# A change to a kernel

A Trainium2 kernel in raw Bass. Each change is traced through the code before it is run; then its result is given, and at the end why.

## The inputs

The reference program's inputs, by name, type and shape:

~~~text
x: float32 [3125, 128]
src: int32 [53125]
dst: int32 [53125]
L0_gnn_W: float32 [128, 128]
L0_gnn_b: float32 [128]
L0_gnn_gamma: float32 [128]
L0_gnn_beta: float32 [128]
L1_gnn_gcn_w: float32 [128, 128]
L1_gnn_gcn_b: float32 [128]
L1_gnn_gat_w: float32 [128, 256]
L1_gnn_att_src: float32 [2, 128]
L1_gnn_att_dst: float32 [2, 128]
L1_gnn_gat_b: float32 [128]
L1_gnn_ln_gamma: float32 [128]
L1_gnn_ln_beta: float32 [128]
L2_gnn_W: float32 [5, 256, 256]
L2_gnn_w_ih: float32 [768, 256]
L2_gnn_w_hh: float32 [768, 256]
L2_gnn_b_ih: float32 [768]
L2_gnn_b_hh: float32 [768]
L2_gnn_l0_w: float32 [256, 384]
L2_gnn_l0_b: float32 [256]
L2_gnn_l1_w: float32 [128, 256]
L2_gnn_l1_b: float32 [128]
L3_gnn_W_map: float32 [128, 128]
L3_gnn_b_map: float32 [128]
L3_gnn_W1: float32 [128, 64]
L3_gnn_att_src1: float32 [8, 8]
L3_gnn_att_dst1: float32 [8, 8]
L3_gnn_b1: float32 [64]
L3_gnn_W2: float32 [64, 128]
L3_gnn_att_src2: float32 [1, 128]
L3_gnn_att_dst2: float32 [1, 128]
L3_gnn_b2: float32 [128]
~~~

## The kernel

This version passes the check below. Parts that the changes do not touch are left out, as marked.

~~~python
from contextlib import ExitStack
import numpy as np
import concourse.bass as bass
from concourse import mybir
F32 = mybir.dt.float32
BF16 = mybir.dt.bfloat16
I32 = mybir.dt.int32
F16 = mybir.dt.float16
F32R = mybir.dt.float32r
ALU = mybir.AluOpType
ACT = mybir.ActivationFunctionType
AX = mybir.AxisListType
P = 128
# ... lines 14 to 16 left out
NT = -(-N // P)
# ... lines 18 to 24 left out
REAL = ET + NT - 1
KJ = 7
KP = 64
STEPS = KP * KJ
HEADS = 8
ROWS = 64 + HEADS
SUMS = ROWS + HEADS + 1
EG = 4
# ... lines 33 to 44 stand in the diff
EPS = 1e-5
S2 = 256
LAYERS = 5
W = 16
NW = 196
ND = NW * W
ROW = NT * W
# ... lines 52 to 57 left out
HRING = 8
# ... lines 59 to 71 left out
NGC = 8
GCN_TILES = (2, 3, 3, 3, 3, 3, 4, 4)
# ... lines 74 to 86 left out
class Chain:
    def __init__(self, nc, name):
        self.nc, self.name = nc, name
        self.done = nc.alloc_semaphore(name + "_done")
        self.landed = nc.alloc_semaphore(name + "_landed")
        self.fetched = nc.alloc_semaphore(name + "_fetched")
# ... lines 93 to 154 left out
def grid(ap, at, rows, width, pitch=EPR):
# ... lines 156 to 162 left out
class EdgeTables:
    def __init__(self, k, st, ps):
        nc = k.nc
        self.k, self.ps = k, ps
        sb = lambda name, shape, dt=F32: k.sb("tables_" + name, shape, dt, st)
# ... lines 168 to 184 left out
        self.add_f, self.over = sb("add_f", [1, STEPS]), sb("over", [1, 4, STEPS])
        self.tail = sb("tail", [P, 1])
        (self.drawn, self.loaded, self.made, self.stored, self.counted, self.fetched, self.kept, self.turned, self.taken,
         self.placed, self.ended) = (
            nc.alloc_semaphore("tables_" + n) for n in (
# ... lines 190 to 219 left out
    def vector_rows(self, e):
        k, ps, made = self.k, self.ps, self.made
# ... lines 222 to 243 left out
        e.tensor_scalar(self.tile_i[0:KP, :], ps[0:KP, 7, 480:480 + KJ], -1.0, None, ALU.add).then_inc(made, 1)
        e.tensor_scalar(self.tile_c[:], ps[0:KP, 7, 480:480 + KJ], -1.0, None, ALU.add)
        e.scalar_tensor_tensor(self.win_r[:], ps[0:1, 7, 0:STEPS], -1.0, self.step_row[0:1, :], ALU.mult, ALU.add).then_inc(made, 1)
        e.wait_ge(made, 8)
        e.tensor_tensor(self.win_c[:], self.step_c[:], self.tile_c[:], ALU.subtract)
        e.tensor_scalar(self.add_f[:], self.win_r[:], float(SUMS), float(SUMS), ALU.mult, ALU.add)
        e.tensor_scalar(k.tab_r[:], self.win_r[:], 3.0 * HEADS, 3.0 * HEADS, ALU.mult, ALU.add).then_inc(made, 1)
        e.wait_ge(made, 9)
        e.tensor_scalar(self.win128[:], self.win_c[:], float(P), None, ALU.mult).then_inc(made, 1)
        for b in range(4):
            inst = e.tensor_scalar(self.over[:, b, :], self.win_r[:], 6.0 * (b + 1) - 1.0, 512.0 - 6 * SUMS, ALU.is_ge, ALU.mult)
        inst.then_inc(self.placed, 1)
# ... lines 256 to 264 stand in the diff
        part = lambda n: self.rows[0:KP, :, n * P:(n + 1) * P]
        e.wait_ge(made, 10)
        e.wait_ge(self.fetched, 16 * KJ)
        for j in range(KJ):
            inst = e.tensor_scalar(self.place_r[:, j, :], self.rows[0:KP, j, P:2 * P], self.win128[:, j:j + 1], None, ALU.subtract)
        e.tensor_scalar(self.sf[:], part(0), -float(NSRC), None, ALU.add)
        e.tensor_tensor(self.bf[:], part(1), self.win128[:].unsqueeze(2).to_broadcast([KP, KJ, P]), ALU.subtract).then_inc(made, 1)
# ... lines 272 to 277 left out
        e.tensor_tensor(self.last_r[:], part(3), self.valid_r[:], ALU.mult).then_inc(made, 1)
        e.wait_ge(made, 14)
        e.tensor_scalar(k.cut[:, 0], self.start_r[:], -BIG, None, ALU.mult)
        e.tensor_scalar(k.cut[:, 1], self.last_r[:], -BIG, None, ALU.mult).then_inc(made, 1)
# ... lines 282 to 285 left out
        e.tensor_copy(self.any8[:], self.any_f[:].unsqueeze(3).to_broadcast([KP, 2, KJ, 8])).then_inc(made, 1)
    def vector_steps(self, e):
        k, ps = self.k, self.ps
# ... lines 289 to 298 left out
        for at in (slice(KP - 1, CHUNK_AT[-2], KP), slice(CHUNK_AT[-1] - 1, CHUNK_AT[-1])):
            e.scalar_tensor_tensor(k.last[:, at], k.valid[:, at], self.tail[:, 0:1], k.last[:, at], ALU.mult, ALU.max)
    def scalar_steps(self, e):
        k, ps = self.k, self.ps
# ... lines 303 to 307 left out
        ps = self.ps
# ... lines 309 to 316 left out
    def tensor_turn(self, e):
        ps, ident = self.ps, self.k.ident
# ... lines 319 to 327 left out
class SpansNorm:
    TILES = 21
    BIAS, STAT, MERGE, SPREAD, ROOT, INVERSE, SCALE = 3, 4, 15, 18, 20, 22, 24
    def __init__(self, k, st, rows):
        self.gamma, self.beta, self.bias = rows
        self.stats, self.both = k.sb("norm_stats", [P, NT, 6], F32, st), k.sb("norm_both", [P, NT, 2], F32, st)
# ... lines 334 to 337 left out
        self.steps, self.eased, self.added = (k.nc.alloc_semaphore("ends_" + n) for n in ("steps", "eased", "added"))
# ... lines 339 to 390 left out
class Kernel:
# ... lines 392 to 395 left out
    def name(self, what):
        self.count += 1
        return f"{what}_{self.count}"
    def sb(self, what, shape, dt=F32, stack=None, side=None):
        return (stack or self.stack).enter_context(self.nc.sbuf_tensor(self.name(what), shape, dt, side=side))
    def far(self, what, shape, dt=F32, stack=None):
        return self.sb(what, shape, dt, stack, "right")
    def dram(self, what, shape, dt=F32):
        return self.nc.dram_tensor(self.name(what), shape, dt, kind="Internal").ap()
    def psum(self, stack, shape=(P, 8, 512)):
        return stack.enter_context(self.nc.psum_tensor(self.name("psum"), list(shape), F32))
    def constants(self):
        sb = self.sb
        self.ident = sb("ident", [P, P])
        self.iota = sb("iota", [P, P])
        self.pidx = sb("pidx", [P, 1])
        self.ones = sb("ones", [P, P])
# ... lines 413 to 417 left out
        self.begun, self.begins = self.nc.alloc_semaphore("begun"), 0
# ... lines 419 to 439 left out
    def edge_places(self):
        self.row_2 = self.far("b2", [P, D])
        self.w_all2 = self.far("w2", [64, D + 2])
        self.w2, self.wa2 = self.w_all2[:, 0:D], self.w_all2[:, D:D + 2].rearrange("p (a h) -> p a h", a=2)
        self.edge_stack = ExitStack()
        far = lambda *a: self.far(*a, stack=self.edge_stack)
        self.edge_table = self.dram("edge_table", [NP, ROWS])
        self.edge_hx, self.edge_ad = far("edge_hx", [P, NT, ROWS]), far("edge_ad", [P, NT, HEADS])
# ... lines 448 to 453 stand in the diff
        self.last = far("last", [P, STEPS])
        self.cut = far("cut", [KP, 2, KJ, P], BF16)
        self.rows_start = far("rows_start", [8, STEPS])
        self.rows_last = far("rows_last", [8, STEPS])
    def adjacency(self, h, own, parts, norms, cols, ident_h, loaded):
        nc = self.nc
        self.adj = self.dram("adj", [P, NW, ROW], F16)
        st = ExitStack()
        keyt, lowt = self.sb("keyt", [P, BP], F32, st), self.sb("lowt", [P, LP], F16, st)
        route_r, until_r = self.sb("route_r", [1, LP], I32, st), self.sb("until_r", [1, NW], I32, st)
        node = self.sb("node", [P, NT], F32, st)
        tile_i, before = self.sb("node_tile", [P, NT], I32, st), self.sb("node_before", [P, NT], F32, st)
# ... lines 466 to 468 left out
        ps = self.psum(st)
# ... lines 470 to 482 left out
    def adjacency_tables(self, ps, keyt, lowt, route_r, until_r, iota_hot, iota_low, nodes, norm, fold, h, norms, first_w):
        nc = self.nc
        st = ExitStack()
        sb = lambda *a: self.sb(*a, stack=st)
# ... lines 487 to 502 left out
        (loaded, stored, fetched, counted, made, turned, taken, walls) = (nc.alloc_semaphore("pairs_" + n) for n in (
            "loaded", "stored", "fetched", "counted", "made", "turned", "taken", "walls"))
        drawn, nodes_in = nc.alloc_semaphore("pairs_drawn"), nc.alloc_semaphore("nodes_in")
        node, node_tile, before, dst_rows = nodes
# ... lines 507 to 512 left out
        stats, both = sb("first_stats", [P, NT, 6]), sb("first_both", [P, NT, 2])
        numbered, spread, compared, tiled, normed, rooted, listed = (nc.alloc_semaphore("nodes_" + n) for n in (
            "numbered", "spread", "compared", "tiled", "normed", "rooted", "listed"))
        flat = ps[:].rearrange("p b n -> p (b n)")
# ... lines 517 to 668 left out
    def adjacency_counts(self, ps, keyt, lowt, route_r, until_r, iota_hot, iota_low, nodes, norm, fold, h, first_w, own,
                         parts, norms, cols, ident_h, loaded):
        nc = self.nc
        st = ExitStack()
        hot = self.sb("count_hot", [P, HRING, ROW], F16, st)
# ... lines 674 to 676 left out
        blank, hots, made, evicted, freed = (nc.alloc_semaphore("counts_" + n) for n in (
# ... lines 678 to 680 left out
        flat = ps[:].rearrange("p b n -> p (b n)")
        node, node_tile, before, dst_rows = nodes
# ... lines 683 to 685 left out
        until, after = self.sb("node_until", [P, NT], F32, st), self.sb("node_after", [P, NT], F32, st)
        step_on = self.sb("node_step_on", [P, 2, P], F32, st)
        deg, root = self.sb("node_degree", [P, NT], F32, st), self.sb("node_root", [P, NT], F32, st)
        brought, under, summed, ended, moved, degree = (nc.alloc_semaphore("degree_" + n) for n in (
# ... lines 690 to 698 left out
        folds, kept = nc.alloc_semaphore("fold_made"), nc.alloc_semaphore("fold_kept")
# ... lines 700 to 709 left out
        with nc.Block() as block:
# ... lines 711 to 738 left out
            def _(e):
                def degrees(at):
# ... lines 741 to 768 left out
                    elif at > 2 * rounds + 6:
                        n, part = divmod(at - 2 * rounds - 7, 3)
# ... lines 771 to 900 left out
    def gcn_spans(self):
        ends = [P * sum(GCN_TILES[:c]) for c in range(NGC + 1)]
        spans = [(lo, min(ND, hi)) for lo, hi in zip(ends, ends[1:])]
        return spans, [[(t, min(P, hi - t * P)) for t in range(lo // P, -(-hi // P))] for lo, hi in spans]
    def gcn_first(self, parts, norms, x1, batch, load, cols, stream, ident_h, loaded, ahead):
        nc = self.nc
        st = ExitStack()
        ps = self.psum(st)
# ... lines 909 to 913 left out
        widened, streamed, taken, own_in, seen, normed, rooted, given, also = (
            nc.alloc_semaphore("first_" + n) for n in (
# ... lines 916 to 1002 left out
    def gcn_second(self, parts, out, ht, rows, weights, cols, stream, loaded, mixed, batch, first_stats, w1, ident_h, spent):
        nc = self.nc
        st = ExitStack()
        bias, gamma, beta = rows
        ps = self.psum(st)
        sums = self.sb("gcn_sums", [P, 2, GC], F32, st)
        stats, both = self.sb("gcn_stats", [P, NT, 6], F32, st), self.sb("gcn_both", [P, NT, 2], F32, st)
        scale, shift = self.sb("gcn_scale", [P, NT], F32, st), self.sb("gcn_shift", [P, NT], F32, st)
        widened, streamed, near, far, summed, turned, own_in, begun, steps, rooted, eased, back, kept = (
            nc.alloc_semaphore("second_" + n) for n in (
                "widened", "streamed", "near", "far", "summed", "turned", "own_in", "begun", "steps", "rooted", "eased", "back", "kept"))
        brought, laid, added, merged, roots, scaled, rows_v, rows_a, faced, featured, produced = (
            nc.alloc_semaphore("entry_" + n) for n in (
# ... lines 1016 to 1295 left out
        (low, _, _), (high, _, _) = self.lanes
        low.run(high, *others)
    def to_features(self, ps, h, ht, width=D):
        flat = ps[:].rearrange("p b n -> p (b n)")
# ... lines 1300 to 1311 left out
    def layer_norm(self, st, x, d, gamma=None, beta=None, taken=None):
        stats = taken if taken is not None else self.sb("stats", [P, NT, 6], F32, st)
        both = self.sb("mean_var", [P, NT, 2], F32, st)
# ... lines 1315 to 1344 left out
    def row(self, name, st, parts=P):
# ... lines 1346 to 1368 left out
    def edge_attend(self, finish, spare_g, spare_t):
        c = self.c
        st = ExitStack()
        table, hx, ad = self.edge_table, self.edge_hx, self.edge_ad
        high = self.sb("edge_high", [P, 2, NT, HEADS], F32, st)
        tab = self.sb("edge_tab", [P, NT, 3, HEADS], BF16, st)
        ps = self.psum(st)
# ... lines 1376 to 1386 left out
    def edge_chunks(self, ps, table, acc, ad, high, tab, spare_g, spare_t):
        nc = self.nc
        st = ExitStack()
        floor, minus, out_r, tab_r = self.floor, self.minus, self.out_r, self.tab_r
        begun = nc.alloc_semaphore("edge_begun")
        end, groups = len(CHUNKS) - 1, REAL // EG
        tiles = KP // SROWS
        free_g = spare_g[:].rearrange("p t w -> p (t w)")
        masked, logit, top = (free_g[:, n * KP * HEADS:(n + 1) * KP * HEADS].rearrange("p (s h) -> p s h", h=HEADS) for n in range(3))
        part = spare_t[:, 0:NT * SUMS].rearrange("p (t w) -> p t w", w=SUMS)
        fwd, bwd = (spare_t[:, NP - (n + 1) * tiles * P:NP - n * tiles * P].rearrange("p (i q) -> p i q", q=P) for n in range(2))
        rows = self.sb("edge_rows", [P, 2, KP, SUMS], F32, st)
        hot = self.sb("edge_hot", [P, KP, P], F32, st)
# ... lines 1400 to 1404 left out
        one = self.sb("edge_one", [P, RING, EG * P], F16, st)
        cut = self.sb("edge_cut", [P, 2, KJ, tiles, P], BF16, st)
        carry = self.sb("edge_carry", [HEADS, 2 * (KP + 2)], F32, st)
        chosen = self.sb("edge_chosen", [P, 2, tiles, SROWS], F32, st)
        carried = self.sb("edge_carried", [P, 2, tiles], F32, st)
        spread_rows = self.sb("edge_spread_rows", [KP, KP, HEADS], BF16, st)
        of_head = self.sb("edge_of_head", [P, HEADS], F32, st)
# ... lines 1412 to 1425 stand in the diff
        src_in = [nc.alloc_semaphore(f"edge_src_in{b}") for b in range(2)]
        flat = ps[:].rearrange("p b n -> p (b n)")
        by_line = ps[:, 5, :].rearrange("p (i q) -> p i q", i=tiles)
# ... lines 1429 to 1438 stand in the diff
        due = [min(groups, 60 + 10 * c) for c in range(end + 1)]
        assert all(EG * due[c] >= first_step[c] + size[c] for c in range(end + 1))
        assert all(-(-n // PART) == KP // PART for n in size)
        share = KP // PART
        share_of = lambda c, q: range(q * PART, min(size[c], (q + 1) * PART))
        half = KP // 2
        side = [c % 2 for c in range(end + 1)]
        row = lambda c: rows[:, side[c], 0:size[c], :]
        arrival = side
        landed = [16 * sum(by_pool[k] for k in range(c + 1) if arrival[k] == arrival[c]) for c in range(end + 1)]
        steps = lambda c: slice(first_step[c], first_step[c] + size[c])
# ... lines 1450 to 1455 left out
        pieces = [(way, i, lo, min(KJ, lo + 4)) for way in range(2) for i in range(tiles) for lo in range(0, KJ, 4)]
        with nc.Block() as block:
# ... lines 1458 to 1487 left out
            def _(e):
# ... lines 1489 to 1498 left out
                def find(share):
                    for m, lo, hi in share:
                        if lo == 0:
                            e.wait_ge(src_in[m % 2], 16 * (m // 2) + 16)
                        for t in range(lo, hi):
                            n = m * NT + t
                            if n >= RING:
                                e.wait_ge(pulled, n - RING + 1)
                            e.tensor_scalar(one[:, n % RING, :], src_wide[:, m % 2, :], self.tile_ids[:, t:t + 1], None,
                                            ALU.is_equal).then_inc(ones, 1)
                def draw(m):
                    c, s = batches[m]
                    e.wait_ge(pulled, (m + 1) * NT)
                    if c >= 2:
                        e.wait_ge(summed, share * (c - 1))
                    for j in range(2):
# ... lines 1515 to 1542 stand in the diff
                e.memset(carry[:], -BIG)
                e.memset(zero[:], 0.0)
                e.tensor_copy(tab[:, :, 0, :], ad[:])
                e.tensor_tensor(high[:, 0], ad[:], acc[:, :, 64:72], ALU.add).then_inc(begun, 1)
                e.wait_ge(split, 2)
                e.tensor_tensor(part[:, :, 0:ROWS], part[:, :, 0:ROWS], parts[:, :, 1, :], ALU.subtract).then_inc(begun, 1)
                e.wait_ge(begun, 2)
                e.memset(acc[:, :, 64:72], 1.0)
                e.scalar_tensor_tensor(high[:, 0], high[:, 0], NEG, high[:, 0], ALU.mult, ALU.max)
                e.tensor_tensor(ad[:], ad[:], tab[:, :, 0, :], ALU.subtract).then_inc(begun, 1)
                e.wait_ge(begun, 4)
                e.tensor_copy(tab[:, :, 1, :], ad[:]).then_inc(begun, 1)
                e.wait_ge(begun, 5)
                e.tensor_tensor(ad[:], ad[:], tab[:, :, 1, :], ALU.subtract).then_inc(begun, 1)
                e.wait_ge(begun, 6)
                e.tensor_copy(tab[:, :, 2, :], ad[:]).then_inc(begun, 1)
# ... lines 1559 to 1564 left out
                for c in range(end + 1):
# ... lines 1566 to 1583 left out
                    if c == 0:
                        e.wait_ge(packed, len(pieces))
                        e.wait_ge(copied, 2)
# ... lines 1587 to 1589 left out
                    for i, m, j, at in lines_of(c):
                        e.tensor_tensor_scan(fwd[0:m, i, :], cut[0:m, 0, j, at, :], by_line[0:m, i, :], -BIG, ALU.add, ALU.max)
                        inst = e.tensor_tensor_scan(bwd[0:m, i, ::-1], cut[0:m, 1, j, at, ::-1], by_line[0:m, i, ::-1], -BIG,
                                                    ALU.add, ALU.max)
                    inst.then_inc(first, 1)
                    e.wait_ge(first, 2 * c + 1)
                    of_steps = of_step[:].unsqueeze(1).to_broadcast([P, tiles, SROWS])
                    if c:
                        e.wait_ge(carried_in, 2 * c)
# ... lines 1599 to 1608 stand in the diff
                    e.wait_ge(carries_up, c + 1)
                    e.tensor_tensor(chosen[:].rearrange("p w i s -> p (w i) s"), back,
                                    of_step[:].unsqueeze(1).to_broadcast([P, 2 * tiles, SROWS]), ALU.mult).then_inc(carried_in, 1)
                    e.wait_ge(carried_in, 2 * c + 1)
                    e.tensor_reduce(carried[:], chosen[:], AX.X, ALU.add).then_inc(carried_in, 1)
                    e.wait_ge(carried_in, 2 * c + 2)
# ... lines 1615 to 1628 left out
                    e.tensor_tensor(top[:, 0:n], peak[:, 0:n], on_dst[:, steps(c), :], ALU.add).then_inc(falls, 1)
                    e.wait_ge(falls, 4 * c + 1)
                    e.scalar_tensor_tensor(top[:, 0:n], top[:, 0:n], NEG, top[:, 0:n], ALU.mult, ALU.max).then_inc(falls, 1)
                    e.wait_ge(falls, 4 * c + 2)
                    e.wait_ge(logits, 3 * c + 3)
                    e.tensor_tensor(logit[:, 0:n], logit[:, 0:n], top[:, 0:n], ALU.subtract).then_inc(falls, 1)
                    e.wait_ge(falls, 4 * c + 3)
# ... lines 1636 to 1672 stand in the diff
                        e.wait_ge(begun, 2 * n - 1)
                    e.copy(parts[:, :, n, :], part[:, :, 0:ROWS] if n else acc[:]).then_inc(split, 1)
                near(0)
                near(1)
                near(2)
                for n, (way, i, lo, hi) in enumerate(pieces):
                    e.wait_ge(spread, n + 1)
                    e.copy(cut[:, way, lo:hi, i, :], ps[:, n % 4, 0:(hi - lo) * P].rearrange("p (j q) -> p j q", q=P)).then_inc(packed, 1)
                for c in range(end + 1):
                    n = size[c]
                    for q in range(share):
                        if c and q == share - 1:
                            take(c - 1)
                        if c:
                            e.wait_ge(summed, share * (c - 1) + q + 1)
                        for s in share_of(c, q):
                            k = first_step[c] + s
                            inst = e.activation(hot[:, s, :], self.iota[:], ACT.Abs, bias=minus[:, k:k + 1])
                        inst.then_inc(hots, 1)
# ... lines 1692 to 1706 stand in the diff
                def pack(n):
                    way, i, lo, hi = pieces[n]
                    if n >= 4:
                        e.wait_ge(packed, n - 3)
                    e.matmul(ps[:, n % 4, 0:(hi - lo) * P], spread_rows[:, i * SROWS:(i + 1) * SROWS, :].rearrange("p s h -> p (s h)"),
                             self.cut[:, way, lo:hi, :].rearrange("p j q -> p (j q)"), start=True, stop=True).then_inc(spread, 1)
                def offsets(g, n, turn):
                    regs = tab_regs[2 * EG * turn:2 * EG * turn + n * EG]
                    e.load(regs, tab_r[0:1, g * EG:(g + n) * EG])
                    return [e.snap(r, min_val=0, max_val=3 * HEADS * (NT - 1)) for r in regs]
# ... lines 1717 to 1724 left out
                def pull(share):
                    for m, lo, hi in share:
                        if lo == 0:
                            if m:
                                e.wait_ge(drawn, m)
                            for b in (6, 7):
                                e.matmul(ps[:, b, 0:6 * ROWS], zero[:, 0:P], zero[:, 0:6 * ROWS], start=True, stop=False,
                                         skip_group_check=True)
                        for t in range(lo, hi):
                            e.wait_ge(ones, m * NT + t + 1)
                            for s in range(EG):
                                mm = e.matmul(ps[:, 6 + s // 2, (s % 2) * 3 * ROWS:(s % 2 + 1) * 3 * ROWS],
                                              one[:, (m * NT + t) % RING, s * P:(s + 1) * P],
                                              parts[:, t].rearrange("p n w -> p (n w)"), start=False, stop=t == NT - 1,
                                              skip_group_check=True)
                            mm.then_inc(pulled, 1)
                def line_up(c):
                    e.wait_ge(logits, 3 * c + 1)
                    for i, m, _, _ in lines_of(c):
                        mm = e.transpose(by_line[0:m, i, :], masked[:, i * SROWS:i * SROWS + m // HEADS, :].rearrange("p s h -> p (s h)"),
                                         self.ident[:])
# ... lines 1746 to 1754 stand in the diff
                def carries_of(c):
                    e.wait_ge(carries, c + 1)
                    e.matmul(small, to_heads[:].rearrange("p s h -> p (s h)"),
                             carry[:].rearrange("p (w x) -> p w x", w=2)[:, :, 0:KP], start=True, stop=True).then_inc(carries_up, 1)
                def peaks_of(c):
                    e.wait_ge(second, 2 * c + 2)
# ... lines 1761 to 1770 stand in the diff
                def sums(c):
                    drawing = len(of_chunk[c + 1])
                    slots = NT * drawing + 3 * (drawing - 1)
                    pulls_at = {}
                    for i, m in enumerate(of_chunk[c + 1]):
                        for t in range(NT):
                            s = 4 + (t + (NT + 3) * i) * (size[c] - 6) // max(slots, size[c] - 6)
                            pulls_at.setdefault(s, []).append((m, t, t + 1))
# ... lines 1779 to 1784 stand in the diff
                            e.wait_ge(hots, 2 * (share * c + s // PART) + 2)
                        if s == half:
                            e.wait_ge(marks, 3 * c + 3)
# ... lines 1788 to 1793 stand in the diff
                            mm.then_inc(summed, 1)
                        pulls = pulls_at.get(s, [])
                        pull(pulls)
                        if not pulls and half <= s < size[c] - 1:
                            self.keep_busy(e, ps[:, 5, :], 1)
                def look_ups(c):
                    lo = due[c - 1] if c else 0
                    pairs = [(g, min(2, due[c] - g)) for g in range(lo, due[c], 2)]
                    ahead = offsets(*pairs[0], 0) if pairs else None
                    for m, (g, n) in enumerate(pairs):
                        of = ahead
                        if m + 1 < len(pairs):
                            ahead = offsets(*pairs[m + 1], (m + 1) % 2)
                        for i in range(n):
                            if g + i < len(pieces):
                                pack(g + i)
                            look_up(g + i, of[i * EG:(i + 1) * EG])
                e.wait_ge(copied, 1)
                e.wait_ge(split, 3)
                for m in of_chunk[0]:
                    pull([(m, 0, NT)])
                e.wait_ge(drawn, len(of_chunk[0]))
                e.wait_ge(begun, 7)
# ... lines 1817 to 1835 stand in the diff
        st = ExitStack()
        w, wa = weights
        kdim = w.shape[0]
        h1 = self.sb("gat_h", [P, NT, heads, D + 1], F32, st)
        y = ht[:].rearrange("p (t w) -> p t w", w=D)
# ... lines 1841 to 1845 left out
        ps = self.psum(st)
# ... lines 1847 to 1849 left out
    def dense_weights(self, ps, h1, y, node_a, q, as2, as8, b4, shift, ident_h, wide_d, ht, w_all, wa, heads, load, norm):
        nc = self.nc
        st = ExitStack()
# ... lines 1853 to 1859 left out
        ends = total + 2 - heads
# ... lines 1861 to 1870 left out
        high = self.sb("gat_high", [P, heads, nt], F32, st)
# ... lines 1872 to 1889 left out
        most, turned, small, spread, rowed, widened, copied, primed, relus, lowered, exps, weighed, summed, inverse, kept, own, ready, given, terms, step, reach, reached = (
            nc.alloc_semaphore(self.name("gat_" + n)) for n in names)
        loaded = [nc.alloc_semaphore(self.name(f"gat_loaded{b}")) for b in range(ring)]
        also = nc.alloc_semaphore(self.name("gat_also")) if load else None
# ... lines 1894 to 1898 left out
        def ahead(g):
# ... lines 1900 to 1912 left out
        with nc.Block() as block:
# ... lines 1914 to 1926 left out
            def _(e):
# ... lines 1928 to 1955 left out
                def settle(u, n):
                    k = len(tiles[u])
                    at = slice(tiles[u][0][0], tiles[u][0][0] + k)
                    now, top, left = high[:, :, 0:k], peak[:, :, 0:k], r2[:, :, 0:k]
                    part, by_tile = r2_parts[:, 0:k, :, :], left.rearrange("p h t -> p t h")
# ... lines 1961 to 2134 left out
            def _(e):
# ... lines 2136 to 2150 left out
                def lower(g):
# ... lines 2152 to 2155 left out
                    e.matmul(ps[:, 4 + g % 3, 0:width(u)], pick[:, h, :], r2_rows[:, u % 2, 0:width(u)], start=False, stop=False,
                             skip_group_check=True).then_inc(lowered, 1)
# ... lines 2158 to 2213 left out
    def gcn_layers(self):
        c, ins = self.c, self.ins
        st = ExitStack()
# ... lines 2217 to 2234 left out
        ahead = [self.nc.alloc_semaphore(f"second_loaded{s}") for s in range(2)]
        line = lambda v: v.rearrange("h c -> (h c)") if len(v.shape) == 2 else v
        def load(e, done):
            for t, n in ((w1, "L1_gnn_gcn_w"), (w, "L1_gnn_gat_w")):
                e.dma_start(t[:], ins[n]).then_inc(done, 16)
            for j, n in enumerate(("L1_gnn_att_src", "L1_gnn_att_dst")):
                e.dma_start(att[:, j, :], line(ins[n]).partition_broadcast(P)).then_inc(done, 16)
            for t, n in zip(self.rows_1, ("gcn_b", "ln_gamma", "ln_beta", "gat_b")):
                e.dma_start(t[:], line(ins["L1_gnn_" + n]).partition_broadcast(P)).then_inc(done, 16)
            return 8
# ... lines 2245 to 2256 left out
    def two_head_layer(self, ht, weights):
# ... lines 2258 to 2265 left out
        def finish(y):
            steps, eased, added = norm.steps, norm.eased, norm.added
            rest = slice(norm.TILES, NT)
            pieces = (slice(0, 7), slice(7, 14), slice(14, norm.TILES), rest)
# ... lines 2270 to 2315 left out
        def load(e, done):
            for j in range(2):
                e.dma_start(self.whh[:, j, :], self.ins["L2_gnn_w_hh"][j * P:(j + 1) * P, :]).then_inc(done, 16)
            for t, name in ((self.bih, "L2_gnn_b_ih"), (self.bhh, "L2_gnn_b_hh")):
                for j in range(6):
                    e.dma_start(t[:, j:j + 1], self.ins[name][j * P:(j + 1) * P].rearrange("(p a) -> p a", a=1)).then_inc(done, 16)
            e.wait_ge(done, 14 * 16)
# ... lines 2323 to 2327 left out
    def gated_layer(self):
        nc = self.nc
        st = ExitStack()
# ... lines 2331 to 2336 left out
        ahead = nc.alloc_semaphore("dense_ahead")
# ... lines 2338 to 2353 left out
        ps = self.psum(loop)
# ... lines 2355 to 2359 left out
        ps = self.psum(mlp)
# ... lines 2361 to 2365 left out
        (hidden, hidden_in, final, final_in, turned, x_in, rest, given, folds, got, folded, added, stated, merged, spread, rooted,
         inverse, scaled, normed, back, kept, products, tabled, written) = (nc.alloc_semaphore("mlp_" + n) for n in (
            "hidden", "hidden_in", "final", "final_in", "turned", "x_in", "rest", "given", "folds", "got", "folded", "added",
            "stated", "merged", "spread", "rooted", "inverse", "scaled", "normed", "back", "kept", "products", "tabled", "written"))
        pieces = [(lo, min(ND, lo + 4 * P)) for lo in range(0, ND, 4 * P)]
# ... lines 2371 to 2378 left out
        both, wide_b = self.sb("w1_wa", [P, ROWS + HEADS], F32, mlp), self.sb("wide_b_map", [P, P], F32, mlp)
# ... lines 2380 to 2404 left out
        with nc.Block() as block:
# ... lines 2406 to 2497 left out
            def _(e):
                def ease(q):
# ... lines 2500 to 2591 left out
    def gated_steps(self, ps, state, parts, brz, cols, stream, folded, work, load_dense, away):
        nc = self.nc
        st = ExitStack()
# ... lines 2595 to 2601 left out
        widened, streamed, summed, made, reset, update, tanhs, steps, turned, high, low, weights = (
            nc.alloc_semaphore("gates_" + w) for w in (
                "widened", "streamed", "summed", "made", "reset", "update", "tanh", "steps", "turned", "high", "low", "weights"))
        loaded = [nc.alloc_semaphore(f"gates_loaded{b}") for b in range(2)]
        blank, moments, rooted, eased_v, eased_a, given, filled, front, back, x_away, state_away = (
            nc.alloc_semaphore("entry_" + w) for w in (
# ... lines 2608 to 2610 left out
        flat = ps[:].rearrange("p b n -> p (b n)")
        both = self.sb("gate_both", [P, NT, 2], F32, st)
# ... lines 2613 to 2616 left out
        drawn = lambda q: (2 + 2 * (q % 3)) * 512
# ... lines 2618 to 2633 left out
        with nc.Block() as block:
# ... lines 2635 to 2749 left out
            def _(e):
# ... lines 2751 to 2773 left out
                def split(layer, k):
# ... lines 2775 to 2837 left out
            def _(e):
# ... lines 2839 to 2874 left out
                def split(layer, k):
# ... lines 2876 to 2914 left out
        st = ExitStack()
# ... lines 2916 to 2972 left out
~~~

## The check

Each version is built for the chip and then run in the instruction-level simulator with its race detector on. The run must end, and the outputs must be finite and agree with the reference within bounds. A version can fail by a data race, a semaphore race, a deadlock, NaN or inf, wrong values, a read of memory that it has not written, or a refusal by the build. The simulator fills memory that was never written with NaN and refuses most reads of bytes that still belong to an earlier tile.

## Change 1, to the kernel above

~~~diff
--- before.py
+++ after.py
@@ -33,12 +33,12 @@
 SROWS = P // HEADS
 CHUNKS = (64, 64, 64, 64, 64, 64, 56)
 DRAWN = (4, 8, 8, 8, 8, 8, 8)
-HEAD = 12
 NSRC = NP // 2 - 32
 RING = 12
 PRING = 6
 HRING_T = 3
 PART = 16
+HELD_AT = 8
 CHUNK_AT = tuple(sum(CHUNKS[:c]) for c in range(len(CHUNKS)))
 BIG = 1e30
 NEG = 0.2
@@ -256,9 +256,10 @@
         e.wait_ge(self.placed, 1)
         e.tensor_tensor(self.over[:, 0:2, :], self.over[:, 0:2, :], self.over[:, 2:4, :], ALU.add).then_inc(self.placed, 1)
         e.tensor_scalar(self.tail[:], k.pidx[:], P - 1.0, None, ALU.is_equal)
-        e.wait_ge(self.placed, 2)
+        e.tensor_copy(k.part_r[:], self.add_f[:, 0:STEPS:KP]).then_inc(self.placed, 1)
+        e.wait_ge(self.placed, 3)
         e.tensor_tensor(self.add_f[:], self.add_f[:], self.over[:, 0, :], ALU.add).then_inc(self.placed, 1)
-        e.wait_ge(self.placed, 3)
+        e.wait_ge(self.placed, 4)
         e.tensor_tensor(k.out_r[:], self.add_f[:], self.over[:, 1, :], ALU.add)
     def vector_places(self, e):
         k, made = self.k, self.made
@@ -448,6 +449,7 @@
         self.row_1 = far("b1", [P, 64])
         self.fold_1, self.fold_b = far("fold_1", [P, ROWS + HEADS]), far("fold_b", [P, ROWS + HEADS])
         self.out_r, self.tab_r = far("edge_out_r", [1, STEPS], I32), far("edge_tab_r", [1, STEPS], I32)
+        self.part_r = far("edge_part_r", [1, KJ], I32)
         self.floor, self.minus = far("edge_floor", [P, STEPS]), far("edge_minus", [P, STEPS])
         self.src_idx = far("src_idx", [P, STEPS], I32)
         self.valid = far("valid", [P, STEPS])
@@ -1412,14 +1414,17 @@
         of_step = self.sb("edge_of_step", [P, SROWS], F32, st)
         to_heads = self.sb("edge_to_heads", [HEADS, SROWS, HEADS], F32, st)
         gone = self.sb("edge_gone", [P, NT], F32, st)
+        node_col = self.sb("edge_node_col", [P, 1], F32, st)
+        fix = self.sb("edge_fix", [1, SUMS], F32, st)
+        ease = self.sb("edge_ease", [1, HEADS], F32, st)
         fall = self.sb("edge_fall", [P, 2, NT, HEADS], F32, st)
         zero = self.sb("edge_zero", [P, 512], BF16, st)
         names = ("hots_t", "products", "added", "logits", "lines", "first", "ends_up", "carries", "carries_up", "carried_in",
                  "second", "peaks_up", "falls", "weights", "filled", "marks", "hots", "summed", "taken", "present", "eased", "joined",
-                 "copied", "spread", "packed", "ones", "pulled", "drawn", "split")
+                 "copied", "spread", "packed", "ones", "pulled", "drawn", "split", "passed", "node_up", "node_in", "held", "eases", "fixed", "fixes")
         (hots_t, products, added, logits, lines, first, ends_up, carries, carries_up, carried_in,
          second, peaks_up, falls, weights, filled, marks, hots, summed, taken, present, eased, joined,
-         copied, spread, packed, ones, pulled, drawn, split) = (
+         copied, spread, packed, ones, pulled, drawn, split, passed, node_up, node_in, held, eases, fixed, fixes) = (
             nc.alloc_semaphore("edge_" + n) for n in names)
         fetched = [nc.alloc_semaphore(f"edge_fetched{b}") for b in range(2)]
         place_in = [nc.alloc_semaphore(f"edge_place_in{b}") for b in range(PRING)]
@@ -1429,10 +1434,13 @@
         peak = ps[:, 5, :].rearrange("p (s h) -> p s h", h=HEADS)
         weight = peak
         small = ps[:, 4, SUMS + 3:SUMS + 3 + P]
+        held_row = ps[0:1, 4, 216:216 + SUMS]
+        held_heads = held_row[:, 0:64].rearrange("p (h c) -> p h c", h=HEADS)
         ends = small.rearrange("p (w s) -> p w s", w=2)
         back = small.rearrange("p (n s) -> p n s", s=SROWS)
         product = lambda g: ps[:, 5 + g % 3, 0:EG * 3 * HEADS]
         size, first_step = CHUNKS, CHUNK_AT
+        assert all(at == KP * c for c, at in enumerate(first_step))
         by_pool = [size[c] - DRAWN[c] for c in range(end + 1)]
         batches = [(c, s) for c in range(end + 1) for s in range(by_pool[c], size[c], EG)]
         of_chunk = [[m for m, (k, _) in enumerate(batches) if k == c] for c in range(end + 1)] + [[], []]
@@ -1515,28 +1523,40 @@
                         of = ps[:, 6 + j, 0:6 * ROWS].rearrange("p (s n w) -> p s w n", n=3, w=ROWS)
                         inst = e.tensor_reduce(row(c)[:, s + 2 * j:s + 2 * j + 2, 0:ROWS], of, AX.X, ALU.add)
                     inst.then_inc(drawn, 1)
-                def join_most(c):
-                    e.wait_ge(taken, c + 1)
+                def join_most():
+                    e.wait_ge(taken, end + 1)
                     e.tensor_scalar(gone[:], part[:, :, SUMS - 1], -1.0, BIG, ALU.add, ALU.mult).then_inc(present, 1)
-                    e.wait_ge(present, 4 * c + 1)
-                    if c:
-                        e.wait_ge(joined, 2 * c)
+                    e.wait_ge(present, 1)
                     e.tensor_tensor(fall[:, 1], part[:, :, 72:80], per_node(gone[:]), ALU.add).then_inc(present, 1)
-                    e.wait_ge(present, 4 * c + 2)
-                    e.tensor_tensor(high[:, (c + 1) % 2], high[:, c % 2], fall[:, 1], ALU.max).then_inc(present, 1)
-                    e.wait_ge(present, 4 * c + 3)
-                    e.tensor_tensor(fall[:, 0], high[:, c % 2], high[:, (c + 1) % 2], ALU.subtract)
-                    e.tensor_tensor(fall[:, 1], fall[:, 1], high[:, (c + 1) % 2], ALU.subtract).then_inc(present, 1)
-                def join_sums(c):
-                    e.wait_ge(eased, c + 1)
-                    if c:
-                        e.wait_ge(joined, 2 * c)
+                    e.wait_ge(present, 2)
+                    e.tensor_tensor(high[:, 1], high[:, 0], fall[:, 1], ALU.max).then_inc(present, 1)
+                    e.wait_ge(present, 3)
+                    e.tensor_tensor(fall[:, 0], high[:, 0], high[:, 1], ALU.subtract)
+                    e.tensor_tensor(fall[:, 1], fall[:, 1], high[:, 1], ALU.subtract).then_inc(present, 1)
+                def join_sums():
+                    e.wait_ge(eased, 1)
                     e.tensor_tensor(by_head(acc[:, :, 0:64]), by_head(acc[:, :, 0:64]), channels(fall[:, 0]), ALU.mult)
                     e.tensor_tensor(by_head(part[:, :, 0:64]), by_head(part[:, :, 0:64]), channels(fall[:, 1]), ALU.mult)
                     e.tensor_tensor(acc[:, :, 64:72], acc[:, :, 64:72], fall[:, 0], ALU.mult)
                     e.tensor_tensor(part[:, :, 64:72], part[:, :, 64:72], fall[:, 1], ALU.mult).then_inc(joined, 1)
-                    e.wait_ge(joined, 2 * c + 1)
+                    e.wait_ge(joined, 1)
                     e.tensor_tensor(acc[:], acc[:], part[:, :, 0:72], ALU.add).then_inc(joined, 1)
+                def ease_held(c):
+                    e.wait_ge(held, c)
+                    e.wait_ge(falls, 4 * c + 2)
+                    if c > 1:
+                        e.wait_ge(fixed, c - 1)
+                    e.tensor_tensor(ease[:], held_row[:, 72:80], top[0:1, 0, :], ALU.subtract).then_inc(passed, 1)
+                    e.wait_ge(passed, 3 * (c - 1) + 2)
+                    e.tensor_scalar(ease[:], ease[:], 0.0, None, ALU.min).then_inc(passed, 1)
+                def fix_held(c):
+                    e.wait_ge(eases, c)
+                    if c > 1:
+                        e.wait_ge(fixes, c - 1)
+                    e.scalar_tensor_tensor(fix[:, 0:64].rearrange("p (h c) -> p h c", h=HEADS),
+                                           ease[:].unsqueeze(2).to_broadcast([1, HEADS, 8]), -1.0, held_heads, ALU.add, ALU.mult)
+                    e.scalar_tensor_tensor(fix[:, 64:72], ease[:], -1.0, held_row[:, 64:72], ALU.add, ALU.mult)
+                    e.tensor_scalar(fix[:, 72:SUMS], held_row[:, 72:SUMS], -1.0, None, ALU.mult).then_inc(fixed, 1)
                 e.tensor_copy(spread_rows[:], self.ident[0:KP, 0:KP].unsqueeze(2).to_broadcast([KP, KP, HEADS])).then_inc(copied, 1)
                 e.wait_ge(split, 1)
                 e.tensor_tensor(part[:, :, 0:ROWS], acc[:], parts[:, :, 0, :], ALU.subtract).then_inc(begun, 1)
@@ -1599,10 +1619,14 @@
                     e.tensor_tensor(chosen[:, 0], fwd[:, :, P - 1].unsqueeze(2).to_broadcast([P, tiles, SROWS]), of_steps, ALU.mult)
                     e.tensor_tensor(chosen[:, 1], bwd[:, :, 0].unsqueeze(2).to_broadcast([P, tiles, SROWS]), of_steps,
                                     ALU.mult).then_inc(first, 1)
+                    if c:
+                        e.wait_ge(carries_up, c)
+                        e.tensor_copy(carry[:, 0:1], carry[:, KP:KP + 1]).then_inc(passed, 1)
+                        e.wait_ge(passed, 3 * (c - 1) + 1)
                     e.wait_ge(ends_up, c + 1)
                     if n < KP:
                         e.memset(carry[:, KP + 1 + n:KP + 2 + n], -BIG)
-                    e.tensor_tensor_scan(carry[:, 1:n + 1], self.rows_start[:, steps(c)], ends[0:HEADS, 0, 0:n], -BIG,
+                    e.tensor_tensor_scan(carry[:, 1:n + 1], self.rows_start[:, steps(c)], ends[0:HEADS, 0, 0:n], carry[:, 0:1],
                                          ALU.add, ALU.max)
                     e.tensor_tensor_scan(carry[:, KP + 1:KP + 1 + n][:, ::-1], self.rows_last[:, steps(c)][:, ::-1],
                                          ends[0:HEADS, 1, 0:n][:, ::-1], -BIG, ALU.add, ALU.max).then_inc(carries, 1)
@@ -1636,37 +1660,35 @@
                     e.scalar_tensor_tensor(logit[:, 0:n], logit[:, 0:n], 0.0, per_step(floor[:, steps(c)]), ALU.min, ALU.add).then_inc(falls, 1)
                     e.tensor_copy(row(c)[:, :, 80], self.last[:, steps(c)])
                     e.tensor_tensor(row(c)[:, :, 72:80], top[:, 0:n], per_step(self.last[:, steps(c)]), ALU.mult).then_inc(marks, 1)
+                    if c:
+                        ease_held(c)
                     e.wait_ge(weights, c + 1)
                     for at in (slice(0, half), slice(half, n)):
                         e.tensor_tensor(by_head(row(c)[:, at, 0:64]), by_head(row(c)[:, at, 0:64]), channels(weight[:, at]),
                                         ALU.mult).then_inc(marks, 1)
+                        if c and at.start == 0:
+                            fix_held(c)
                     ahead = of_chunk[c + 1]
                     if ahead:
-                        find([(ahead[0], 0, HEAD)])
-                    if c:
-                        join_most(c - 1)
-                    if ahead:
-                        find([(ahead[0], HEAD, NT)])
-                    if c:
-                        join_sums(c - 1)
+                        find([(ahead[0], 0, NT)])
                     for m, then in zip(ahead, ahead[1:]):
-                        find([(then, 0, HEAD)])
+                        find([(then, 0, RING)])
                         draw(m)
-                        find([(then, HEAD, NT)])
+                        find([(then, RING, NT)])
                     if ahead:
                         draw(ahead[-1])
-                join_most(end)
-                join_sums(end)
+                join_most()
+                join_sums()
             @block.scalar
             def _(e):
                 def take(c):
                     e.wait_ge(summed, share * (c + 1))
                     if c:
-                        e.wait_ge(joined, 2 * c)
+                        e.wait_ge(held, c)
                     e.copy(part[:, 0:24, :].rearrange("p (b t) w -> p b (t w)", b=4), ps[:, 0:4, 0:6 * SUMS])
                     e.copy(part[:, 24, :], ps[:, 4, 0:SUMS]).then_inc(taken, 1)
-                def ease_off(c):
-                    e.wait_ge(present, 4 * c + 4)
+                def ease_off():
+                    e.wait_ge(present, 4)
                     e.activation(fall[:], fall[:], ACT.Exp).then_inc(eased, 1)
                 def near(n):
                     if n:
@@ -1692,15 +1714,22 @@
                         e.wait_ge(hots, 2 * (share * c + q) + 1)
                         at = slice(share_of(c, q)[0], share_of(c, q)[-1] + 1)
                         e.activation(hot[:, at, :], hot[:, at, :], ACT.Relu, bias=self.ones[:, 0:1], scale=-1.0).then_inc(hots, 1)
+                    if c:
+                        e.wait_ge(node_up, c)
+                        e.copy(node_col[:], ps[:, 4, 300:301]).then_inc(node_in, 1)
                     e.wait_ge(falls, 4 * c + 4)
                     e.activation(weight[:, 0:n], logit[:, 0:n], ACT.Exp).then_inc(weights, 1)
                     e.activation(row(c)[:, :, 64:72], logit[:, 0:n], ACT.Exp).then_inc(filled, 1)
                     if c:
-                        ease_off(c - 1)
+                        e.wait_ge(passed, 3 * c)
+                        e.activation(ease[:], ease[:], ACT.Exp).then_inc(eases, 1)
                 take(end)
-                ease_off(end)
+                ease_off()
             @block.tensor
             def _(e):
+                first_regs = [e.alloc_register(self.name("edge_first_reg"))]
+                part_regs = [e.alloc_register(self.name("edge_part_reg"))]
+                flat_part = part.rearrange("p t w -> p (t w)")
                 out_regs = [e.alloc_register(self.name("edge_out_reg")) for _ in range(4)]
                 tab_regs = [e.alloc_register(self.name("edge_tab_reg")) for _ in range(4 * EG)]
                 flat_tab = tab[:].rearrange("p t n h -> p (t n h)")
@@ -1746,9 +1775,7 @@
                     mm.then_inc(lines, 1)
                 def ends_of(c):
                     e.wait_ge(first, 2 * c + 2)
-                    if c:
-                        e.wait_ge(taken, c)
-                    else:
+                    if c == 0:
                         e.wait_ge(copied, 2)
                     e.matmul(ends[0:HEADS, :, :].rearrange("p w s -> p (w s)"), of_head[:],
                              chosen[:].rearrange("p w i s -> p (w i s)"), start=True, stop=True).then_inc(ends_up, 1)
@@ -1761,10 +1788,22 @@
                     for i, m, _, _ in lines_of(c):
                         mm = e.transpose(ps[:, 5, i * P:i * P + m], fwd[0:m, i, :], self.ident[0:m, 0:m])
                     mm.then_inc(peaks_up, 1)
-                def clear(c):
-                    if c == 0:
-                        e.wait_ge(packed, len(pieces))
-                    e.wait_ge(carried_in, 2 * c + 1)
+                def node_of(c):
+                    e.wait_ge(hots, 2 * share * c + 2)
+                    if c > 1:
+                        e.wait_ge(node_in, c - 1)
+                    e.transpose(ps[:, 4, 300:301], hot[0:1, 0, :], self.ident[0:1, 0:1]).then_inc(node_up, 1)
+                def hold(c):
+                    e.load(part_regs, self.part_r[0:1, c:c + 1])
+                    at = e.snap(part_regs[0], min_val=0, max_val=SUMS * (NT - 1))
+                    e.wait_ge(node_in, c)
+                    e.wait_ge(taken, c)
+                    if c > 1:
+                        e.wait_ge(fixed, c - 1)
+                    e.matmul(held_row, node_col[:], flat_part[:, bass.ds(at, SUMS)], start=True, stop=True).then_inc(held, 1)
+                def clear():
+                    e.wait_ge(packed, len(pieces))
+                    e.wait_ge(carried_in, 1)
                     for b in range(5):
                         n = 6 * SUMS if b < 4 else SUMS
                         e.matmul(ps[:, b, 0:n], zero[:, 0:P], zero[:, 0:n], start=True, stop=False, skip_group_check=True)
@@ -1779,6 +1818,9 @@
                     assert all(s < size[c] - 1 for s in pulls_at)
                     e.wait_ge(marks, 3 * c + 2)
                     e.wait_ge(filled, c + 1)
+                    if c:
+                        e.load(first_regs, out_r[0:1, first_step[c]:first_step[c] + 1])
+                        to_first = e.snap(first_regs[0], min_val=0, max_val=4 * 512)
                     for s in range(size[c]):
                         k = first_step[c] + s
                         if s % PART == 0:
@@ -1788,6 +1830,10 @@
                         if k % 4 == 0:
                             e.load(out_regs, out_r[0:1, k:k + 4])
                             to = [e.snap(r, min_val=0, max_val=4 * 512) for r in out_regs]
+                        if c and s == HELD_AT:
+                            e.wait_ge(fixed, c)
+                            e.matmul(flat[:, bass.ds(to_first, SUMS)], hot[0:1, 0, :], fix[:], start=False, stop=False,
+                                     skip_group_check=True).then_inc(fixes, 1)
                         mm = e.matmul(flat[:, bass.ds(to[k % 4], SUMS)], hot[:, s, :], row(c)[:, s, :], start=False,
                                       stop=False, skip_group_check=True)
                         if s % PART == PART - 1 or s == size[c] - 1:
@@ -1817,19 +1863,24 @@
                 for c in range(end + 1):
                     look_ups(c)
                     line_up(c)
+                    if c:
+                        node_of(c)
                     ends_of(c)
                     carries_of(c)
+                    if c:
+                        hold(c)
                     peaks_of(c)
-                    clear(c)
+                    if c == 0:
+                        clear()
                     sums(c)
                     if of_chunk[c + 1]:
                         e.wait_ge(drawn, of_chunk[c + 1][-1] + 1)
-                for r in out_regs + tab_regs:
+                for r in out_regs + tab_regs + part_regs + first_regs:
                     e.free_register(r)
         nc.clear_and_free_semaphores([
             hots_t, products, added, logits, lines, first, ends_up, carries, carries_up, carried_in,
             second, peaks_up, falls, weights, filled, marks, hots, summed, taken, present, eased, joined,
-            copied, spread, packed, ones, pulled, drawn, split, begun] + fetched + place_in + src_in)
+            copied, spread, packed, ones, pulled, drawn, split, passed, node_up, node_in, held, eases, fixed, fixes, begun] + fetched + place_in + src_in)
         st.close()
     def dense_attend(self, ht, weights, heads, finish, load=None, norm=None):
         c = self.c
~~~

### Trace

1. The hunks in order.
   - Constants: `HEAD` goes and `HELD_AT = 8` comes.
   - `vector_rows`: new `k.part_r` copy; the `placed` counts shift by one.
   - `edge_places`: `part_r` [1, 7] I32.
   - `edge_chunks` allocations: `node_col`, `fix`, `ease` and seven semaphores.
   - Views: `held_row` is bank 4, columns 216 to 296, partition 0.
   - Vector: one final join instead of one per chunk; `ease_held`, `fix_held`; the carry copy and the scan's initial operand; `find` regrouped.
   - Scalar: `take` waits on `held`; `node_col` copied from bank 4 column 300; Exp on `ease`.
   - Tensor: two register lists; `ends_of` loses its `taken` wait; `node_of` and `hold` are new; `clear` runs once; a fix matmul stands at step 8.
   - The main loop and the semaphore clearing follow.

2. `part_r`. `add_f` is covered by `wait_ge(made, 9)`, since the `tab_r` write after it on the same engine posts 9. `over` posts `placed` 1, the sum 2, the copy 3. The in-place add waits for 3 and posts 4, and `out_r` waits for 4. 448 / 64 gives 7 entries, matching KJ. The value is 81 times the tile, a column of `flat_part`. These lines close it.

3. Do sums survive without a clear per chunk? Banks 0 to 3: the other `start=True` writer is `pack`. There are 2 x 4 x 2 = 16 pieces, all issued in `look_ups(0)` because `due[0]` is 60, and `clear` waits for `packed` 16. Bits in banks 0 to 3 then stay set.

4. Bank 4 holds tile 24 in columns 0 to 80, with `small` at 84 to 211. The Trainium skill's PSUM page says a `first_mm` matmul clears the written bits of the whole bank on the quadrants it writes, not the data. `carries_of(c)` writes 128 partitions with `start=True`, so tile 24's bits are clear before every `sums(c)` from chunk 1 on, and its first write there overwrites. Would earlier sums be lost? Steps run in tile order: 440 steps over 25 tiles, about 17 each, and tile 24 is last, while chunk 6 spans 384 to 439. Tile 24 should lie wholly in chunk 6, after `carries_of(6)` and `hold(6)`. The first write overwrites zeros and the rest add. Earlier `take` calls read the zeros from `clear`. No loss, provided the tiles are near that size.

5. The fix arithmetic. `fix` is (ease - 1) x held for columns 0 to 71 and -held for 72 to 80, added through row 0 of `hot`. A node not seen earlier has held = 0, hence a fix of zero. The tail mark on the last step of each earlier chunk (63, 127, 191, 255, 319, 383) registers a split node's peak and count; the fix removes them and the new chunk adds its own. The scan starts from `carry[:, 0:1]`, copied from column 64 of the previous chunk, so `top` includes the earlier peak and ease is at most 1. At c = 0 it is -BIG from the memset. Values are sound.

6. Counters. `passed` is posted three times per chunk: 3(c-1)+1, +2, +3; the Exp waits for 3c. For c = 1: 1, 2, 3. For c = 6: 16, 17, 18. `hots` 2·4·c + 2 is the Relu of q = 0, which covers `hot` step 0. The fix matmul at step 8 comes before the `summed` of step 15, so `hot` step 0 is not yet overwritten. `fixes` guards `fix`, and `fixed` guards `ease` and `held_row`.

7. Deadlock? `hold(c)` needs `node_in` c, `taken` c and `fixed` c-1. Scalar reaches `take(c-1)` and the node copy once `sums(c-1)` has ended. `ease_held(c)` on Vector comes after `carries`, so PE can pass. `sums(c)` starts on `marks` 3c+2, posted before `fix_held(c)`. At step 8 it needs `fixed`, which needs the Exp, which needs only `passed`. `find` over 25 tiles with 12 slots needs pulls from step 4 on, which PE supplies. No cycle.

8. Operand legality. `ease_held` and the `fix_held` instructions each have one PSUM input, on partition 0. `held_row` is an 81-column fp32 matmul in one bank, `node_col` is [P, 1], and the transpose turns [1, 128] into [128, 1]. Legal. Growth is a few hundred bytes per partition.

9. Bank 4 ordering after the waits that were dropped. The PSUM page says two engines on one bank and quadrant collide whatever the columns, reads included, and that the guard must go by bank. Is `ends_of(c)` ordered against `take(c-1)`, which reads `ps[:, 4, 0:SUMS]` on Scalar? The removed line `e.wait_ge(taken, c)` did that. `node_of(c)` waits for `hots` 8c+2, posted at q = 0, whereas `take(c-1)` stands at q = 3, later in Scalar's program. `ends_of` waits for `first` 2c+2 from Vector, whose former `taken` wait in `join_most(c-1)` is gone as well. No printed line orders them; Vector's left-out lines might.

10. `node_of(c)` posts `node_up`, then Scalar copies column 300 of bank 4 on all partitions. PE's next bank 4 writes, `ends_of` and `carries_of`, do not wait for `node_in`; only `hold` does. This pair too is unordered in the printed code.

11. The tightest pair is in `hold(c)`. `carries_of(c)` posts `carries_up` c+1, and Vector at once runs the `chosen` multiply that reads `back`, which is bank 4, columns 84 to 211, all 128 partitions. PE goes straight on to `hold(c)`, whose waits are `node_in` c, `taken` c and `fixed` c-1. None is posted by that Vector instruction or after it: `fixed` c-1 belongs to the previous chunk. The old `clear(c)` waited for `carried_in` 2c+1, precisely that multiply's post, and stood after `peaks_of`; now only c = 0 keeps it. For c = 1, `hold` writes bank 4, partition 0, in quadrant 0, while Vector may be reading bank 4 in quadrant 0. With the three waits met early, the two run at the same time. Byte ranges are disjoint (216 to 296 against 84 to 211), but bank and quadrant are one.

12. Weighing. Counters, values, space and cycles close. Three bank 4 pairs lack an order, and the one in step 11 is unordered from the printed lines and close in time from chunk 1 on. The main doubt is whether the detector reports a bank conflict on disjoint columns; if it does not, the version should pass. The forecast is a PSUM bank conflict between `hold(1)` and Vector's read of `back`, or one of the two Scalar reads of bank 4.

Verdict before the run: it fails with a data race (chance of passing: 42 in 100).

### Result

The version failed with a data race.

~~~text
PsumBankConflict: PSUM bank conflict (core 0): PE WRITE(psum_862) and the earlier Activation READ(psum_862) both use PSUM bank 4, partitions 0-31, and nothing orders them: the earlier instruction is Activation instruction #1838 and engine PE is only synchronized with Activation instructions through #1802.
Prior Instruction I-32739 : ACT TensorCopy out=[dt.float32@ht3_859_set+1944:[[3200, 128], [1, 81]]] in=[dt.float32@psum_862_set+2048:[[4096, 128], [1, 81]]]  update:S[edge_taken]++1
Current Instruction I-36254 :  PE Matmult wait:S[edge_hots]>=10 out=[dt.float32@psum_862_set+2348:[[4096, 128], [1, 1]]] in=[dt.float32@ident_1_set:[[128, 1], [1, 1]], dt.float32@edge_hot_864_set:[[8192, 1], [1, 128]]] start_tensor_calc=True stop_tensor_calc=True is_transpose=True tile_size=(32, 128) tile_position=(0, 0)  update:S[edge_node_up]++1
~~~

## Trying a fix

Step 9 found it: `node_of(1)` waits only for `edge_hots` 10, while `take(0)`'s read of bank 4 posts `taken` later. The repair supplies `taken` c there, and closes steps 10 and 11 with `node_in` c in `ends_of` and `carried_in` 2c+1 in `hold`.

~~~diff
--- before.py
+++ after.py
@@ -1778,4 +1778,6 @@
                     if c == 0:
                         e.wait_ge(copied, 2)
+                    else:
+                        e.wait_ge(node_in, c)
                     e.matmul(ends[0:HEADS, :, :].rearrange("p w s -> p (w s)"), of_head[:],
                              chosen[:].rearrange("p w i s -> p (w i s)"), start=True, stop=True).then_inc(ends_up, 1)
@@ -1791,4 +1793,5 @@
                 def node_of(c):
                     e.wait_ge(hots, 2 * share * c + 2)
+                    e.wait_ge(taken, c)
                     if c > 1:
                         e.wait_ge(node_in, c - 1)
@@ -1799,4 +1802,5 @@
                     e.wait_ge(node_in, c)
                     e.wait_ge(taken, c)
+                    e.wait_ge(carried_in, 2 * c + 1)
                     if c > 1:
                         e.wait_ge(fixed, c - 1)
~~~

Each bank 4 write now follows the earlier Scalar or Vector read. No wait closes a cycle: `take(c-1)` needs `summed` 4c and `held` c-1, the node copy needs only `node_up` c beyond that, and the `chosen` multiply needs `carries_up` c+1, all posted earlier by PE. Later increments come from the same engines in order. The remaining risk is a second fault in values, or a left-out line that relied on a removed `joined` or `taken` wait. Chance of passing: 76 in 100.

The patched version passed the check.

The pass confirms that `taken` c before `node_of`'s transpose removes the reported conflict; the patched version was not run on a chip. The `node_in` and `carried_in` waits were not tested alone. "Step 9 found it" is too wide: that step asks about `ends_of`, and cites `node_of` only for its `hots` wait. Given up are starting the transpose before `take` ends, starting `ends_of` before the node copy ends and starting `hold` before the `chosen` multiply ends. `hold`'s own `taken` and `node_in` waits are now redundant.

## Why change 1 failed

The rule that decides the case, in the message and the Trainium skill's PSUM page, goes by bank and quadrant, whatever the columns. In the original, PE's first bank 4 write of a later chunk was `ends_of(c)`, since `line_up` writes bank 5, and its `e.wait_ge(taken, c)` protected Scalar's read.

By that page a chip is harmed if the two overlap: `PSUM_COLLISION`, status 1004, and mostly wrong data for the reader.

The trace in hindsight. Step 9 decided it: it found the lost `taken` wait and the order of Scalar's two posts, but asked about `ends_of`. The reported writer, `node_of`, comes earlier on PE.

Step 12 is false in "Three bank 4 pairs lack an order": `node_of(c)` against `take(c-1)` is a fourth. It also put `hold(1)` against `back` first, a pair the message does not name. Step 11 speaks of three waits for c = 1, where `if c > 1` leaves two; its pair stands.

The doubt about disjoint columns is settled: column 300 against 0 to 80 is reported. Step 9 rested partly on Vector's left-out lines, step 4 on a guessed tile size.

The pairs of steps 9, 10 and 11 were not run to a report. The patched version orders all three: `taken` in `node_of` comes before `ends_of` on PE, `ends_of` waits for `node_in`, and `hold` waits for `carried_in` 2c+1.

To carry over. When a change adds a PE write to a PSUM bank ahead of the instruction that held the wait for the bank's reader, or drops that wait, check each PE write to the bank that such a wait no longer precedes, beginning with the first, against every other engine's access by bank and quadrant, whatever the columns.
